# A change to a kernel

A Trainium2 kernel in Tile for eight cores. Each change is traced through the code before it is run; then its result is given, and at the end why.

## The inputs

From the reference program:

~~~python
kernel_name = 'mk_flamingo_gated_d1_seqx_r4_7cbdac'
~~~

The reference program's inputs, by name, type and shape, before any split over the cores:

~~~text
x: bfloat16 [4, 512, 256]
ctx_512: bfloat16 [4, 512, 128]
g_xattn: bfloat16 [1]
g_ffn: bfloat16 [1]
L0_xattn_Wk: bfloat16 [256, 256]
L0_xattn_bk: bfloat16 [256]
L0_xattn_Wq: bfloat16 [256, 256]
L0_xattn_bq: bfloat16 [256]
L0_xattn_Wv: bfloat16 [256, 256]
L0_xattn_bv: bfloat16 [256]
L0_xattn_Wck: bfloat16 [128, 256]
L0_xattn_bck: bfloat16 [256]
L0_xattn_Wcq: bfloat16 [256, 256]
L0_xattn_bcq: bfloat16 [256]
L0_xattn_Wcv: bfloat16 [128, 256]
L0_xattn_bcv: bfloat16 [256]
L0_xattn_Wp: bfloat16 [256, 256]
L0_xattn_bp: bfloat16 [256]
L0_ffn_router_w: bfloat16 [8, 256]
L0_ffn_w1: bfloat16 [8, 256, 512]
L0_ffn_w2: bfloat16 [8, 512, 256]
~~~

## The kernel

This version passes the check below.

~~~python
import numpy as np
import concourse.bass as bass
import concourse.tile as tile
from concourse import mybir
from concourse.kernels.custom_comms.mesh import tile_mesh_allgather_device
F32 = mybir.dt.float32
BF16 = mybir.dt.bfloat16
U32 = mybir.dt.uint32
ACTF = mybir.ActivationFunctionType
ALU = mybir.AluOpType
GROUPS = [list(range(8))]
def input_shard_spec():
    b = ("core_a", "core_b")
    return {"x": (b, None, None), "ctx_512": (b, None, None)}
def _consts():
    m = np.zeros((2, 128, 64), np.float32)
    for p in range(2):
        k = np.arange(128)[:, None]
        i = np.arange(64)[None, :]
        m[p] = (k <= 2 * i + p).astype(np.float32)
    m = np.concatenate([m, m], axis=2)
    ev = np.zeros((128, 2), np.float32)
    r = np.arange(128)
    ev[:, 0] = ((r // 16) % 2 == 0)
    ev[:, 1] = ((r // 16) % 2 == 1)
    io = np.tile(np.arange(8, dtype=np.float32)[None], (128, 1))
    misc = np.concatenate([ev, io, np.eye(128, dtype=np.float32)], axis=1)
    return m, misc
def kernel(tc, ins, outs):
    nc = tc.nc
    out = outs[0]
    pid = nc.partition_id()
    par = pid % 2
    mask_np, misc_np = _consts()
    mask_d = nc.inline_tensor(mask_np)
    misc_d = nc.inline_tensor(misc_np)
    x, ctx = ins["x"], ins["ctx_512"]
    W = {k[len("L0_xattn_"):]: v for k, v in ins.items() if k.startswith("L0_xattn_")}
    rw, w1, w2 = ins["L0_ffn_router_w"], ins["L0_ffn_w1"], ins["L0_ffn_w2"]
    from contextlib import ExitStack
    with ExitStack() as es:
        cst = es.enter_context(tc.tile_pool(name="cst", bufs=1))
        wk = es.enter_context(tc.tile_pool(name="wk", bufs=2))
        psA = es.enter_context(tc.tile_pool(name="psA", bufs=1, space=bass.MemoryType.PSUM))
        def T(shape, dt, name):
            return cst.tile(shape, dt, name=name)
        def WT(shape, dt, tag, bufs=2):
            return wk.tile(shape, dt, tag=tag, name=tag, bufs=bufs)
        pools = {}
        def PS():
            return pools["S"].tile([128, 2, 512], F32, tag="s", name="s")
        acc = psA.tile([128, 512], F32, name="acc")
        msc = psA.tile([128, 512], F32, name="msc")
        def PM(dt=F32):
            return msc if dt == F32 else msc.bitcast(dt)
        xs = T([128, 4, 256], BF16, "xs")
        xv = x[0].rearrange("(t p) c -> p t c", p=128)
        misc = T([128, 138], F32, "misc")
        cs = T([128, 4, 128], BF16, "cs")
        nc.sync.dma_start(xs[:, 0:2, :], xv[:, 0:2, :])
        nc.scalar.dma_start(misc[:], misc_d[:, :])
        nc.sync.dma_start(cs[:], ctx[0].rearrange("(t p) c -> p t c", p=128))
        eyef = misc[:, 10:138]
        wt, bt = {}, {}
        def loadw(n, eng):
            kk = W[n].shape[0] // 128
            t = T([128, kk, 256], BF16, "w_" + n)
            eng.dma_start(t[:], W[n].rearrange("(k p) o -> p k o", p=128))
            wt[n] = t
        def loadb(n, eng):
            t = T([128, 2], BF16, "b_" + n)
            eng.dma_start(t[:], W[n].rearrange("(c p) -> p c", p=128))
            bt[n] = t
        neghalf = T([128, 4], F32, "neghalf")
        gx = T([128, 2], BF16, "gx")
        nc.gpsimd.memset(neghalf[:], -0.5)
        for n in ("bcq", "bck", "bq", "bk"):
            loadb(n, nc.gpsimd)
        for i, n in enumerate(("g_xattn", "g_ffn")):
            nc.gpsimd.dma_start(gx[:, i:i + 1], ins[n][None, :].broadcast_to([128, 1]))
        loadw("Wck", nc.scalar)
        nc.sync.dma_start(xs[:, 2:4, :], xv[:, 2:4, :])
        loadw("Wcq", nc.sync)
        loadw("Wcv", nc.sync)
        loadw("Wk", nc.sync)
        loadw("Wq", nc.sync)
        loadw("Wv", nc.sync)
        loadw("Wp", nc.sync)
        xq = T([128, 2, 256], BF16, "xq")
        xqv = x[0].rearrange("(t i two) c -> i t two c", t=2, two=2)
        eyeb = T([128, 128], BF16, "eyeb")
        nc.vector.tensor_copy(eyeb[:], eyef)
        st = T([128, 4, 6], F32, "st")
        mv = T([128, 4, 2], F32, "mv")
        rs = T([128, 4], F32, "rs")
        rst = T([128, 4], F32, "rst")
        xn = T([128, 4, 256], BF16, "xn")
        xnT = T([128, 2, 512], BF16, "xnT")
        def ln1_stats(t):
            nc.vector.bn_stats(st[:, t, :], xs[:, t, :])
            nc.vector.bn_aggr(mv[:, t, :], st[:, t, :])
        def ln1_rstd(h):
            sl = slice(2 * h, 2 * h + 2)
            nc.vector.tensor_scalar(rs[:, sl], mv[:, sl, 1], 1e-5, None, ALU.add)
            nc.gpsimd.tensor_tensor(rst[:, sl], rs[:, sl], neghalf[:, sl], ALU.pow)
        def ln1_apply(t):
            nc.vector.tensor_scalar(xn[:, t, :], xs[:, t, :], mv[:, t, 0:1], rst[:, t:t + 1],
                                    ALU.subtract, ALU.mult)
        def ln1_T(h, pt):
            pt = pt.bitcast(BF16)[:, 0:512].rearrange("p (k f) -> p k f", k=2)
            for k in range(2):
                for t in range(2):
                    nc.tensor.transpose(pt[:, k, t * 128:(t + 1) * 128],
                                        xn[:, 2 * h + t, k * 128:(k + 1) * 128], eyeb[:])
            nc.vector.tensor_copy(xnT[:, :, h * 256:(h + 1) * 256], pt)
        xnq = xnT.rearrange("c k (i two) -> c k i two", two=2)
        kcT = T([128, 2, 512], BF16, "kcT")
        kT = T([128, 2, 512], BF16, "kT")
        qcm = T([128, 2, 2, 256], BF16, "qcm")
        qm = T([128, 2, 2, 256], BF16, "qm")
        va = {n: T([128, 4, 16, 17], BF16, "va_" + n) for n in ("v", "cv")}
        bf = {n: T([128, 2], F32, "bf_" + n) for n in ("bcq", "bck", "bq", "bk")}
        ev2 = T([128, 2, 256], BF16, "ev2")
        cT = T([128, 512], BF16, "cT")
        def mm_k(n, src, kk, c, k0, kn, pk):
            for k in range(kk):
                rhs = src[:, k, k0:k0 + kn] if kk == 2 else src[:, k0:k0 + kn]
                nc.tensor.matmul(pk, lhsT=wt[n][:, k, c * 128:(c + 1) * 128], rhs=rhs,
                                 start=(k == 0), stop=(k == kk - 1))
        def mm_q(n, c, q0, qn, pq):
            for k in range(2):
                nc.tensor.matmul(pq, lhsT=wt[n][:, k, c * 128:(c + 1) * 128],
                                 rhs=xnq[:, k, q0:q0 + qn, bass.ds(par, 1)],
                                 start=(k == 0), stop=(k == 1))
        def ev_q(bias, dst, c, q0, qn, pq):
            nc.vector.scalar_tensor_tensor(dst[:, c, :, q0:q0 + qn], pq[:, None, :].broadcast_to([128, 2, qn]),
                                           bias[:, c:c + 1], ev2[:, :, 0:qn], ALU.add, ALU.mult)
        def mm_v(n, src, kk, t0, pv):
            for d in range(2):
                for k in range(kk):
                    sl = slice((t0 + d) * 128, (t0 + d + 1) * 128)
                    nc.tensor.matmul(pv[:, d * 256:(d + 1) * 256], lhsT=src[:, k, sl] if kk == 2 else src[:, sl],
                                     rhs=wt[n][:, k, :], start=(k == 0), stop=(k == kk - 1))
        def vsplit(pv):
            return pv.rearrange("p (t h d) -> p t h d", t=2, d=16)
        ps0 = [T([128, 4, 256], BF16, f"p0_{i}") for i in range(4)]
        ps1 = [T([128, 2, 512], BF16, f"p1_{i}") for i in range(4)]
        pcs = [T([128, 2, 512], BF16, f"pc_{i}") for i in range(4)]
        mask = T([128, 1, 128], BF16, "mask")
        class Unit:
            pass
        def heads2(u):
            c, i = divmod(u, 4)
            ha = 8 * c + (0, 4, 1, 5)[i]
            return ha, ha + 2
        def mk(kind, t, u):
            U = Unit()
            U.kind, U.t, U.u = kind, t, u
            if kind == "c":
                U.heads = heads2(u)
                U.ksrc, U.qsrc, U.v = kcT, qcm, "cv"
                U.blocks = [(j, j * 128, t * 128, 128, j * 128) for j in range(4)]
                U.P = pcs[u % 4]
            elif t == 0:
                U.heads = tuple(4 * u + d for d in range(4))
                U.ksrc, U.qsrc, U.v = kT, qm, "v"
                U.blocks = [(1, 0, 64, 64, 0), (0, 64, 0, 128, 128)]
                U.P = ps0[u % 4]
            else:
                U.heads = heads2(u)
                U.ksrc, U.qsrc, U.v = kT, qm, "v"
                U.blocks = [(3, 0, 192, 64, 0), (2, 64, 128, 128, 128), (0, 192, 128, 128, 256),
                            (1, 320, 128, 128, 384)]
                U.P = ps1[u % 4]
            return U
        def S_ops(U):
            if not hasattr(U, "s"):
                U.s = PS()
            nh = len(U.heads)
            res = []
            for b in range(2):
                ops = []
                hs = U.heads[b:b + 1] if nh == 2 else U.heads[2 * b:2 * b + 2]
                for d, h in enumerate(hs):
                    c, hh = divmod(h, 8)
                    s, eo = divmod(hh, 2)
                    for (j, o, q0, qn, _) in U.blocks:
                        base = o + d * 256
                        ops.append((U.s[:, b, base:base + qn],
                                    U.ksrc[32 * s:32 * s + 32, c, j * 128:(j + 1) * 128],
                                    U.qsrc[32 * s:32 * s + 32, c, eo, q0:q0 + qn]))
                res.append(ops)
            return res
        def S_emit(us):
            lists = []
            for U in us:
                lists += S_ops(U)
            n = max(len(l) for l in lists)
            for i in range(n):
                for l in lists:
                    if i < len(l):
                        nc.tensor.matmul(l[i][0], lhsT=l[i][1], rhs=l[i][2], start=True, stop=True)
        def E_emit(U, last=False):
            if U.kind == "c":
                nc.scalar.activation(U.P[:], U.s[:], ACTF.Exp, scale=0.25)
                return
            if U.t == 0:
                nc.scalar.activation(U.P[:, :, 64:256],
                                     U.s.rearrange("p b (d f) -> p (b d) f", f=256)[:, :, 0:192],
                                     ACTF.Exp, scale=0.25)
                n = 4
            else:
                nc.scalar.activation(U.P[:, :, 64:512], U.s[:, :, 0:448], ACTF.Exp, scale=0.25)
                n = 2
            eng = nc.vector if U.t == 0 or last else nc.gpsimd
            eng.tensor_tensor(U.P[:, :, 64:192], U.P[:, :, 64:192],
                                             mask[:].broadcast_to([128, n, 128]), ALU.mult)
        def PV_emit(U):
            for d, h in enumerate(U.heads):
                n = len(U.blocks)
                for i, (j, _, _, _, po) in enumerate(U.blocks):
                    o = U.a0 + (h % 8) * 17
                    nc.tensor.matmul(acc[:, o:o + 17], lhsT=U.P[:, d, po:po + 128],
                                     rhs=va[U.v][:, j, h, :], start=(i == 0), stop=(i == n - 1))
        def norm(a0, hf, dst):
            av = acc[:, a0:a0 + 136].rearrange("p (h d) -> p h d", d=17)
            r = WT([128, 8, 1], F32, "rden")
            nc.vector.reciprocal(r[:], av[:, :, 16:17])
            nc.vector.tensor_tensor(dst[:, hf * 128:hf * 128 + 128].rearrange("p (h d) -> p h d", d=16),
                                    av[:, :, 0:16], r[:].broadcast_to([128, 8, 16]), ALU.mult)
        st2 = T([128, 2, 6], F32, "st2")
        mv2 = T([128, 2, 2], F32, "mv2")
        x1 = T([128, 2, 256], F32, "x1")
        gates = T([128, 2, 8], F32, "gates")
        x2T = T([128, 2, 2, 128], BF16, "x2T")
        ycT = T([128, 2, 2, 128], BF16, "ycT")
        hpre = T([128, 8, 512], BF16, "hpre")
        tg = T([128, 2], F32, "tg")
        bvs = T([128, 2], F32, "bvs")
        xres = T([128, 2, 256], F32, "xres")
        rwT = T([128, 2, 8], F32, "rwT")
        bpb = T([128, 256], BF16, "bpb")
        rws = T([8, 256], BF16, "rws")
        yN = {(k, t): T([128, 256], BF16, f"yN{k}{t}") for k in "cs" for t in range(2)}
        yT = T([128, 2, 2, 128], BF16, "yT")
        def cross_T(t):
            py = PM(BF16)[:, 0:256].rearrange("p (k f) -> p k f", k=2)
            for k in range(2):
                nc.tensor.transpose(py[:, k, :], yN["c", t][:, k * 128:(k + 1) * 128], eyeb[:])
            for k in range(2):
                nc.vector.tensor_scalar(ycT[:, t, k, :], py[:, k, :], bvs[:, k:k + 1], None, ALU.add)
        def self_T(t, k):
            py = PM(BF16)[:, 0:128]
            nc.tensor.transpose(py, yN["s", t][:, k * 128:(k + 1) * 128], eyeb[:])
            nc.vector.tensor_tensor(yT[:, t, k, :], py, ycT[:, t, k, :], ALU.add)
        xn2 = T([128, 2, 256], F32, "xn2")
        x2f = T([128, 2, 2, 128], F32, "x2f")
        def mid_p(t):
            pa = PM()[:, 0:256]
            for k in range(2):
                nc.tensor.matmul(pa, lhsT=yT[:, t, k, :], rhs=wt["Wp"][:, k, :], start=(k == 0), stop=(k == 1))
            nc.vector.scalar_tensor_tensor(x1[:, t, :], pa, tg[:, 0:1], xres[:, t, :], ALU.mult, ALU.add)
            nc.vector.bn_stats(st2[:, t, :], x1[:, t, :])
            nc.vector.bn_aggr(mv2[:, t, :], st2[:, t, :])
            r0 = WT([128, 2], F32, "r0")
            nc.vector.tensor_scalar(r0[:, 0:1], mv2[:, t, 1:2], 1e-5, None, ALU.add)
            nc.gpsimd.tensor_tensor(r0[:, 1:2], r0[:, 0:1], neghalf[:, 0:1], ALU.pow)
            nc.vector.tensor_scalar(xn2[:, t, :], x1[:, t, :], mv2[:, t, 0:1], r0[:, 1:2], ALU.subtract, ALU.mult)
        def mid_T(t):
            px = PM()[:, 0:256].rearrange("p (k f) -> p k f", k=2)
            for k in range(2):
                nc.tensor.transpose(px[:, k, :], xn2[:, t, k * 128:(k + 1) * 128], eyef)
            nc.vector.tensor_copy(x2T[:, t, :, :], px)
            nc.vector.tensor_copy(x2f[:, t, :, :], px)
        def router(t):
            pl = PM()[:, 0:8]
            for k in range(2):
                nc.tensor.matmul(pl, lhsT=x2f[:, t, k, :], rhs=rwT[:, k, :], start=(k == 0), stop=(k == 1))
            lg = WT([128, 8], F32, "lg")
            nc.vector.tensor_copy(lg[:], pl)
            mx = WT([128, 8], F32, "mx")
            ix = WT([128, 8], U32, "ix")
            nc.vector.max_with_indices(mx[:], ix[:], lg[:])
            ixf = WT([128, 2], F32, "ixf")
            nc.vector.tensor_copy(ixf[:], ix[:, 0:2])
            d = WT([128, 4], F32, "d")
            nc.vector.tensor_tensor(d[:, 0:1], mx[:, 0:1], mx[:, 1:2], ALU.subtract)
            return ixf, d
        def router_b(t, ixf, d):
            nc.scalar.activation(d[:, 1:2], d[:, 0:1], ACTF.Tanh, scale=0.5)
            hg = WT([128, 2], F32, "hg")
            nc.vector.tensor_scalar(hg[:, 0:1], d[:, 1:2], 0.5, 0.5, ALU.mult, ALU.add)
            nc.vector.tensor_scalar(hg[:, 1:2], d[:, 1:2], -0.5, 0.5, ALU.mult, ALU.add)
            nc.vector.tensor_scalar(hg[:], hg[:], tg[:, 1:2], None, ALU.mult)
            gb = WT([128, 2, 8], F32, "gb")
            for s in range(2):
                nc.vector.tensor_scalar(gb[:, s, :], misc[:, 2:10], ixf[:, s:s + 1], hg[:, s:s + 1],
                                        ALU.is_equal, ALU.mult)
            nc.vector.tensor_tensor(gates[:, t, :], gb[:, 0, :], gb[:, 1, :], ALU.add)
        def w1_mm(t, e, ph):
            for f in range(4):
                for k in range(2):
                    nc.tensor.matmul(ph[:, f * 128:(f + 1) * 128],
                                     lhsT=w1s[e][:, k, f * 128:(f + 1) * 128], rhs=x2T[:, t, k, :],
                                     start=(k == 0), stop=(k == 1))
        def w2_mm(e, hT, po, c0=0, cn=256):
            for f in range(4):
                nc.tensor.matmul(po, lhsT=hT[:, f * 128:(f + 1) * 128], rhs=w2s[e][:, f, c0:c0 + cn],
                                 start=(f == 0), stop=(f == 3))
        o_t = [T([128, 256], BF16, f"o{t}") for t in range(2)]
        ya = [[T([128, 256], F32, f"ya{t}_{i}") for i in range(2)] for t in range(2)]
        yacc = {}
        def comb(t, e, po, c0=0, cn=256):
            sl = slice(c0, c0 + cn)
            src = yacc.get((t, c0), x1[:, t, sl])
            dst = o_t[t][:, sl] if e == 7 else ya[t][e % 2][:, sl]
            nc.vector.scalar_tensor_tensor(dst, po, gates[:, t, e:e + 1], src, ALU.mult, ALU.add)
            yacc[t, c0] = dst
        every = [T([128, 8, 256], BF16, f"every{t}") for t in range(2)]
        def send(t, n, c0=0, cn=256):
            tile_mesh_allgather_device(tc, every[t][:, :, c0:c0 + cn], o_t[t][:, c0:c0 + cn], "R p f -> S p R f",
                                       replica_groups=GROUPS, stream=n)
            if c0 + cn == 256:
                ov = out.rearrange("b (t i p) c -> t i b (p c)", t=2, p=2)
                nc.sync.dma_start(ov[t], every[t].rearrange("i (b p) c -> i b (p c)", p=2))
        ET = mybir.EngineType
        with tc.manual_schedule(engines={ET.Activation, ET.PE, ET.DVE, ET.Pool}):
            psP = tc.tile_pool(name="psP", bufs=6, space=bass.MemoryType.PSUM)
            pp = psP.__enter__()
            def PP():
                return pp.tile([128, 512], F32, tag="pp", name="pp")
            nc.scalar.preload_act_table(ACTF.Exp)
            ln1_stats(0)
            ln1_stats(1)
            ln1_rstd(0)
            nc.gpsimd.tensor_copy(ev2[:], misc[:, 0:2, None].broadcast_to([128, 2, 256]))
            for n in ("bck", "bcq", "bq", "bk"):
                nc.vector.tensor_copy(bf[n][:], bt[n][:])
            pt = PP().bitcast(BF16)[:, 0:512]
            for t in range(4):
                nc.tensor.transpose(pt[:, t * 128:(t + 1) * 128], cs[:, t, :], eyeb[:])
            nc.scalar.copy(cT[:], pt)
            for c in range(2):
                pk = PP()
                mm_k("Wck", cT, 1, c, 0, 512, pk[:])
                nc.scalar.activation(kcT[:, c, :], pk[:], ACTF.Identity, bias=bf["bck"][:, c:c + 1])
            ln1_stats(2)
            ln1_apply(0)
            ln1_apply(1)
            ln1_stats(3)
            ln1_rstd(1)
            ln1_T(0, PP())
            for t in (0, 2):
                pv = PP()
                mm_v("Wcv", cT, 1, t, pv)
                nc.scalar.copy(va["cv"][:, t:t + 2, :, 0:16], vsplit(pv))
            for c in range(2):
                pq = PP()
                mm_q("Wcq", c, 0, 128, pq[:, 0:128])
                ev_q(bf["bcq"], qcm, c, 0, 128, pq[:, 0:128])
            ln1_apply(2)
            ln1_apply(3)
            w1s, w2s = [], []
            for e in range(8):
                a = T([128, 2, 512], BF16, f"w1_{e}")
                if e == 0:
                    nc.vector.memset(a[0:1, 0, 0:1], 0.0)
                nc.sync.dma_start(a[:], w1[e].rearrange("(k p) f -> p k f", p=128))
                w1s.append(a)
            for e in range(8):
                b = T([128, 4, 256], BF16, f"w2_{e}")
                nc.sync.dma_start(b[:], w2[e].rearrange("(k p) f -> p k f", p=128))
                w2s.append(b)
            nc.gpsimd.dma_start(mask[:], mask_d[bass.ds(par, 1), :, :].rearrange("o p f -> p o f"))
            nc.gpsimd.dma_start(xq[:], xqv[:, :, bass.ds(par, 1), :].rearrange("i t o c -> i t (o c)"))
            nc.gpsimd.memset(va["cv"][:, :, :, 16:17], 1.0)
            loadb("bv", nc.gpsimd)
            loadb("bcv", nc.gpsimd)
            nc.gpsimd.dma_start(bpb[:], W["bp"][None, :].broadcast_to([128, 256]))
            nc.gpsimd.dma_start(rws[:], rw[:, :])
            nc.gpsimd.memset(va["v"][:, :, :, 16:17], 1.0)
            for t_ in ps0 + ps1:
                nc.gpsimd.memset(t_[:, :, 0:64], 0.0)
            psP.__exit__(None, None, None)
            pools["S"] = es.enter_context(tc.tile_pool(name="psS", bufs=3, space=bass.MemoryType.PSUM,
                                                       reuse_waits="tile"))
            order = [("c", 0, range(8)), ("s", 0, range(4)), ("c", 1, range(8)), ("s", 1, range(8))]
            abase = {("c", 0, 0): 0, ("c", 0, 1): 136, ("s", 0, 0): 272, ("s", 0, 1): 0, ("c", 1, 0): 136,
                     ("c", 1, 1): 272, ("s", 1, 0): 0, ("s", 1, 1): 136}
            units = []
            for kind, t, us in order:
                n = 4 if (kind, t) == ("s", 0) else 8
                for u in us:
                    U = mk(kind, t, u)
                    U.hf = u // (n // 2)
                    U.end = u % (n // 2) == n // 2 - 1
                    U.a0 = abase[kind, t, U.hf]
                    units.append(U)
            N = len(units)
            S_emit(units[0:2])
            def f_v(t):
                pv = PM()
                mm_v("Wv", xnT, 2, t, pv)
                nc.vector.tensor_copy(va["v"][:, t:t + 2, :, 0:16], vsplit(pv))
            def f_k(c):
                pk = PM()
                mm_k("Wk", xnT, 2, c, 0, 512, pk[:])
                nc.vector.tensor_scalar(kT[:, c, :], pk[:], bf["bk"][:, c:c + 1], None, ALU.add)
            def f_q(c):
                pq = PM()[:, 0:256]
                mm_q("Wq", c, 0, 256, pq)
                ev_q(bf["bq"], qm, c, 0, 256, pq)
            def f_qc1(c):
                pq = PM()[:, 0:128]
                mm_q("Wcq", c, 128, 128, pq)
                ev_q(bf["bcq"], qcm, c, 128, 128, pq)
            def f_res():
                nc.scalar.activation(tg[:], gx[:], ACTF.Tanh)
                nc.vector.tensor_tensor(bvs[:], bt["bv"][:], bt["bcv"][:], ALU.add)
                bps = T([128, 256], F32, "bps")
                nc.vector.tensor_scalar(bps[:], bpb[:], tg[:, 0:1], None, ALU.mult)
                for t in range(2):
                    nc.vector.tensor_tensor(xres[:, t, :], xq[:, t, :], bps[:], ALU.add)
            def f_rw():
                prw = PM(BF16)[:, 0:16].rearrange("p (k e) -> p k e", k=2)
                for k in range(2):
                    nc.tensor.transpose(prw[:, k, :], rws[:, k * 128:(k + 1) * 128], eyeb[0:8, 0:8])
                nc.vector.tensor_copy(rwT[:], prw)
            rt = {}
            def f_ra(t):
                rt[t] = router(t)
            def f_rb(t):
                router_b(t, *rt[t])
            def f_w1(e):
                ph = PM()
                w1_mm(0, e, ph)
                nc.vector.tensor_copy(hpre[:, e, :], ph[:])
            L = lambda f, *a: (lambda: f(*a))
            NW = 4
            fills = {
                0: ([], [L(f_k, 0)]),
                1: ([L(f_q, 0)], []),
                2: ([L(f_k, 1)], []),
                3: ([L(f_q, 1)], [L(f_v, 0)]),
                4: ([L(f_v, 2)], [L(f_qc1, 0)]),
                5: ([L(f_res)], [L(f_qc1, 1)]),
                6: ([L(cross_T, 0)], [L(self_T, 0, 0)]),
                7: ([L(self_T, 0, 1)], [L(mid_p, 0)]),
                8: ([], [L(f_rw)]),
                9: ([L(mid_T, 0)], []),
                10: ([L(f_w1, 0)], [L(f_ra, 0)]),
                11: ([L(cross_T, 1)], [L(f_w1, 1)]),
                12: ([L(f_rb, 0)], [L(f_w1, 2)]),
                13: ([], [L(self_T, 1, 0)]),
            }
            def PV(i):
                U = units[i]
                PV_emit(U)
                if U.end:
                    norm(U.a0, U.hf, yN[U.kind, U.t])
            units[2].s = PS()
            ln1_T(1, units[2].s[:, 0, :])
            for i in range(0, N, 2):
                before, after = fills[i // 2]
                E_emit(units[i])
                for f in before:
                    f()
                if i > 1:
                    PV(i - 2)
                E_emit(units[i + 1], i + 2 == N)
                if i + 2 < N:
                    S_emit(units[i + 2:i + 4])
                if i > 0:
                    PV(i - 1)
                for f in after:
                    f()
            PV(N - 2)
            PV(N - 1)
            f_w1(3)
            hT = {}
            for e in range(0, NW, 2):
                h = WT([128, 2, 512], BF16, "hT0", 4)
                nc.scalar.activation(h[:], hpre[:, e:e + 2, :], ACTF.Gelu)
                hT[0, e], hT[0, e + 1] = h[:, 0, :], h[:, 1, :]
            pos = {}
            def w2pair(t, e):
                pos[t, e] = PS()
                for d in range(2):
                    w2_mm(e + d, hT[t, e + d], pos[t, e][:, d, 0:256])
            def combs(t, e):
                for d in range(2):
                    comb(t, e + d, pos[t, e][:, d, 0:256])
            phs = {}
            def w1one(t, e):
                if e % 2 == 0:
                    phs[t] = PS()
                w1_mm(t, e, phs[t][:, e % 2, :])
            def gelu(t, e):
                h = WT([128, 2, 512], BF16, "hT%d" % t, 4)
                nc.scalar.activation(h[:], phs[t][:], ACTF.Gelu)
                hT[t, e], hT[t, e + 1] = h[:, 0, :], h[:, 1, :]
            def w1pair(t, e):
                w1one(t, e)
                w1one(t, e + 1)
                gelu(t, e)
            def w2half(e, hf):
                pos[1, e] = PS()
                for d in range(2):
                    w2_mm(e + d, hT[1, e + d], pos[1, e][:, d, 0:128], hf * 128, 128)
            def combh(e, hf):
                for d in range(2):
                    comb(1, e + d, pos[1, e][:, d, 0:128], hf * 128, 128)
            self_T(1, 1)
            w1one(0, 4)
            mid_p(1)
            w1one(0, 5)
            gelu(0, 4)
            w1pair(0, 6)
            mid_T(1)
            w2pair(0, 0)
            combs(0, 0)
            w1pair(1, 0)
            f_ra(1)
            w2pair(0, 2)
            combs(0, 2)
            w1pair(1, 2)
            f_rb(1)
            w2pair(0, 4)
            combs(0, 4)
            w2pair(0, 6)
            combs(0, 6)
            send(0, 0)
            w1pair(1, 4)
            w2half(0, 0)
            combh(0, 0)
            w1pair(1, 6)
            w2half(2, 0)
            combh(2, 0)
            w2half(4, 0)
            combh(4, 0)
            w2half(6, 0)
            combh(6, 0)
            send(1, 1, 0, 128)
            for e in (0, 2, 4, 6):
                w2half(e, 1)
                combh(e, 1)
            send(1, 2, 128, 128)
~~~

## The check

Each version is built for the chip and then run in the instruction-level simulator with its race detector on. The run must end, and the outputs must be finite and agree with the reference within bounds. A version can fail by a data race, a semaphore race, a deadlock, NaN or inf, wrong values, a read of memory that it has not written, or a refusal by the build. The simulator fills memory that was never written with NaN and refuses most reads of bytes that still belong to an earlier tile. Tile gives a tile its slot at its first write; tiles of one tag take their slots in the order in which the code first writes them, while other ready work may be reordered; a deadlock over slots is found when the kernel is built.

## Change 1, to the kernel above

~~~diff
--- before.py
+++ after.py
@@ -76,8 +76,6 @@
         nc.gpsimd.memset(neghalf[:], -0.5)
         for n in ("bcq", "bck", "bq", "bk"):
             loadb(n, nc.gpsimd)
-        for i, n in enumerate(("g_xattn", "g_ffn")):
-            nc.gpsimd.dma_start(gx[:, i:i + 1], ins[n][None, :].broadcast_to([128, 1]))
         loadw("Wck", nc.scalar)
         nc.sync.dma_start(xs[:, 2:4, :], xv[:, 2:4, :])
         loadw("Wcq", nc.sync)
@@ -212,7 +210,7 @@
             else:
                 nc.scalar.activation(U.P[:, :, 64:512], U.s[:, :, 0:448], ACTF.Exp, scale=0.25)
                 n = 2
-            eng = nc.vector if U.t == 0 or last else nc.gpsimd
+            eng = nc.vector if U.t == 0 or U.u > 5 else nc.gpsimd
             eng.tensor_tensor(U.P[:, :, 64:192], U.P[:, :, 64:192],
                                              mask[:].broadcast_to([128, n, 128]), ALU.mult)
         def PV_emit(U):
@@ -243,14 +241,14 @@
         rws = T([8, 256], BF16, "rws")
         yN = {(k, t): T([128, 256], BF16, f"yN{k}{t}") for k in "cs" for t in range(2)}
         yT = T([128, 2, 2, 128], BF16, "yT")
-        def cross_T(t):
-            py = PM(BF16)[:, 0:256].rearrange("p (k f) -> p k f", k=2)
+        def cross_T(t, ps):
+            py = ps.bitcast(BF16)[:, 0:256].rearrange("p (k f) -> p k f", k=2)
             for k in range(2):
                 nc.tensor.transpose(py[:, k, :], yN["c", t][:, k * 128:(k + 1) * 128], eyeb[:])
             for k in range(2):
                 nc.vector.tensor_scalar(ycT[:, t, k, :], py[:, k, :], bvs[:, k:k + 1], None, ALU.add)
-        def self_T(t, k):
-            py = PM(BF16)[:, 0:128]
+        def self_T(t, k, ps):
+            py = ps.bitcast(BF16)[:, 0:128]
             nc.tensor.transpose(py, yN["s", t][:, k * 128:(k + 1) * 128], eyeb[:])
             nc.vector.tensor_tensor(yT[:, t, k, :], py, ycT[:, t, k, :], ALU.add)
         xn2 = T([128, 2, 256], F32, "xn2")
@@ -334,7 +332,7 @@
             ln1_stats(1)
             ln1_rstd(0)
             nc.gpsimd.tensor_copy(ev2[:], misc[:, 0:2, None].broadcast_to([128, 2, 256]))
-            for n in ("bck", "bcq", "bq", "bk"):
+            for n in ("bck", "bcq"):
                 nc.vector.tensor_copy(bf[n][:], bt[n][:])
             pt = PP().bitcast(BF16)[:, 0:512]
             for t in range(4):
@@ -344,20 +342,24 @@
                 pk = PP()
                 mm_k("Wck", cT, 1, c, 0, 512, pk[:])
                 nc.scalar.activation(kcT[:, c, :], pk[:], ACTF.Identity, bias=bf["bck"][:, c:c + 1])
-            ln1_stats(2)
-            ln1_apply(0)
-            ln1_apply(1)
-            ln1_stats(3)
-            ln1_rstd(1)
-            ln1_T(0, PP())
-            for t in (0, 2):
+            def vc(t):
                 pv = PP()
                 mm_v("Wcv", cT, 1, t, pv)
                 nc.scalar.copy(va["cv"][:, t:t + 2, :, 0:16], vsplit(pv))
+            ln1_apply(0)
+            ln1_apply(1)
+            ln1_stats(2)
+            ln1_T(0, PP())
+            vc(0)
+            ln1_stats(3)
+            ln1_rstd(1)
             for c in range(2):
                 pq = PP()
                 mm_q("Wcq", c, 0, 128, pq[:, 0:128])
                 ev_q(bf["bcq"], qcm, c, 0, 128, pq[:, 0:128])
+            vc(2)
+            for n in ("bq", "bk"):
+                nc.vector.tensor_copy(bf[n][:], bt[n][:])
             ln1_apply(2)
             ln1_apply(3)
             w1s, w2s = [], []
@@ -374,6 +376,8 @@
             nc.gpsimd.dma_start(mask[:], mask_d[bass.ds(par, 1), :, :].rearrange("o p f -> p o f"))
             nc.gpsimd.dma_start(xq[:], xqv[:, :, bass.ds(par, 1), :].rearrange("i t o c -> i t (o c)"))
             nc.gpsimd.memset(va["cv"][:, :, :, 16:17], 1.0)
+            for i, n in enumerate(("g_xattn", "g_ffn")):
+                nc.gpsimd.dma_start(gx[:, i:i + 1], ins[n][None, :].broadcast_to([128, 1]))
             loadb("bv", nc.gpsimd)
             loadb("bcv", nc.gpsimd)
             nc.gpsimd.dma_start(bpb[:], W["bp"][None, :].broadcast_to([128, 256]))
@@ -402,18 +406,19 @@
                 pv = PM()
                 mm_v("Wv", xnT, 2, t, pv)
                 nc.vector.tensor_copy(va["v"][:, t:t + 2, :, 0:16], vsplit(pv))
-            def f_k(c):
-                pk = PM()
-                mm_k("Wk", xnT, 2, c, 0, 512, pk[:])
-                nc.vector.tensor_scalar(kT[:, c, :], pk[:], bf["bk"][:, c:c + 1], None, ALU.add)
-            def f_q(c):
-                pq = PM()[:, 0:256]
-                mm_q("Wq", c, 0, 256, pq)
-                ev_q(bf["bq"], qm, c, 0, 256, pq)
-            def f_qc1(c):
-                pq = PM()[:, 0:128]
-                mm_q("Wcq", c, 128, 128, pq)
-                ev_q(bf["bcq"], qcm, c, 128, 128, pq)
+            def f_k(h):
+                pk = PM().rearrange("p (c f) -> p c f", c=2)
+                for c in range(2):
+                    mm_k("Wk", xnT, 2, c, h * 256, 256, pk[:, c, :])
+                for c in range(2):
+                    nc.vector.tensor_scalar(kT[:, c, h * 256:h * 256 + 256], pk[:, c, :], bf["bk"][:, c:c + 1],
+                                            None, ALU.add)
+            def f_q(n, dst, h):
+                pq = PM()[:, 0:256].rearrange("p (c f) -> p c f", c=2)
+                for c in range(2):
+                    mm_q("W" + n[1:], c, h * 128, 128, pq[:, c, :])
+                for c in range(2):
+                    ev_q(bf[n], dst, c, h * 128, 128, pq[:, c, :])
             def f_res():
                 nc.scalar.activation(tg[:], gx[:], ACTF.Tanh)
                 nc.vector.tensor_tensor(bvs[:], bt["bv"][:], bt["bcv"][:], ALU.add)
@@ -422,7 +427,7 @@
                 for t in range(2):
                     nc.vector.tensor_tensor(xres[:, t, :], xq[:, t, :], bps[:], ALU.add)
             def f_rw():
-                prw = PM(BF16)[:, 0:16].rearrange("p (k e) -> p k e", k=2)
+                prw = scratch().bitcast(BF16)[:, 0:16].rearrange("p (k e) -> p k e", k=2)
                 for k in range(2):
                     nc.tensor.transpose(prw[:, k, :], rws[:, k * 128:(k + 1) * 128], eyeb[0:8, 0:8])
                 nc.vector.tensor_copy(rwT[:], prw)
@@ -436,47 +441,59 @@
                 w1_mm(0, e, ph)
                 nc.vector.tensor_copy(hpre[:, e, :], ph[:])
             L = lambda f, *a: (lambda: f(*a))
-            NW = 4
+            NW = 2
+            cur = [0]
+            def scratch():
+                if cur[0] + 2 < N:
+                    U = units[cur[0] + 2]
+                    if not hasattr(U, "s"):
+                        U.s = PS()
+                    return U.s[:, 0, :]
+                return PS()[:, 0, :]
+            def f_ct(t):
+                cross_T(t, scratch())
+            def f_st(t, k):
+                self_T(t, k, scratch())
             fills = {
                 0: ([], [L(f_k, 0)]),
-                1: ([L(f_q, 0)], []),
-                2: ([L(f_k, 1)], []),
-                3: ([L(f_q, 1)], [L(f_v, 0)]),
-                4: ([L(f_v, 2)], [L(f_qc1, 0)]),
-                5: ([L(f_res)], [L(f_qc1, 1)]),
-                6: ([L(cross_T, 0)], [L(self_T, 0, 0)]),
-                7: ([L(self_T, 0, 1)], [L(mid_p, 0)]),
-                8: ([], [L(f_rw)]),
-                9: ([L(mid_T, 0)], []),
-                10: ([L(f_w1, 0)], [L(f_ra, 0)]),
-                11: ([L(cross_T, 1)], [L(f_w1, 1)]),
-                12: ([L(f_rb, 0)], [L(f_w1, 2)]),
-                13: ([], [L(self_T, 1, 0)]),
+                1: ([], [L(f_q, "bq", qm, 0)]),
+                2: ([], [L(ln1_T, 1, msc)]),
+                3: ([], [L(f_v, 0)]),
+                4: ([L(f_rw)], [L(f_q, "bcq", qcm, 1)]),
+                5: ([L(f_ct, 0)], [L(f_q, "bq", qm, 1)]),
+                6: ([L(f_st, 0, 0)], [L(f_k, 1)]),
+                7: ([L(f_st, 0, 1)], [L(mid_p, 0)]),
+                8: ([], [L(f_v, 2)]),
+                9: ([], [L(mid_T, 0)]),
+                10: ([], [L(f_w1, 0)]),
+                11: ([L(f_ct, 1)], [L(f_w1, 1)]),
+                12: ([], [L(f_ra, 0)]),
+                13: ([L(f_st, 1, 0)], []),
             }
             def PV(i):
                 U = units[i]
                 PV_emit(U)
                 if U.end:
                     norm(U.a0, U.hf, yN[U.kind, U.t])
-            units[2].s = PS()
-            ln1_T(1, units[2].s[:, 0, :])
             for i in range(0, N, 2):
+                cur[0] = i
                 before, after = fills[i // 2]
                 E_emit(units[i])
                 for f in before:
                     f()
                 if i > 1:
                     PV(i - 2)
-                E_emit(units[i + 1], i + 2 == N)
+                E_emit(units[i + 1])
                 if i + 2 < N:
                     S_emit(units[i + 2:i + 4])
                 if i > 0:
                     PV(i - 1)
                 for f in after:
                     f()
+                if i == 8:
+                    f_res()
             PV(N - 2)
             PV(N - 1)
-            f_w1(3)
             hT = {}
             for e in range(0, NW, 2):
                 h = WT([128, 2, 512], BF16, "hT0", 4)
@@ -510,11 +527,13 @@
             def combh(e, hf):
                 for d in range(2):
                     comb(1, e + d, pos[1, e][:, d, 0:128], hf * 128, 128)
-            self_T(1, 1)
-            w1one(0, 4)
+            w1one(0, 2)
+            self_T(1, 1, msc)
+            w1one(0, 3)
+            gelu(0, 2)
             mid_p(1)
-            w1one(0, 5)
-            gelu(0, 4)
+            f_rb(0)
+            w1pair(0, 4)
             w1pair(0, 6)
             mid_T(1)
             w2pair(0, 0)
~~~

### Trace

1. The diff, hunk by hunk.
 - The `gx` loads leave the early gpsimd queue. A later hunk puts them after the `va["cv"]` ones memset.
 - Mask multiply engine: `U.t == 0 or U.u > 5` replaces `last`.
 - `cross_T` and `self_T` take a PSUM argument `ps` in place of `PM`.
 - `bf` copies: bck and bcq stay early; bq and bk move after `vc(2)`.
 - Prologue reorder: `vc(t)` wraps the Wcv step; stats, apply and rstd calls move; pool tag `pp`.
 - `f_k(h)` and `f_q(n, dst, h)` cover both c for one column half, in `msc`; `f_qc1` goes.
 - `f_rw` uses `scratch()`; `scratch`, `cur`, `f_ct`, `f_st` are new (tag `s`); NW becomes 2; the `fills` table is rewritten; `ln1_T(1)` goes to `msc`; `f_res` runs at i == 8; `f_w1(3)` goes.
 - Tail: `w1one(0, 2)`, `self_T(1, 1, msc)`, `w1one(0, 3)`, `gelu(0, 2)`, `f_rb(0)`, `w1pair(0, 4)`.

2. `gx`. Its only reader is `nc.scalar.activation(tg[:], gx[:], ACTF.Tanh)` in `f_res`, inside the unit loop. Both DMAs precede that loop, so the write precedes the read in traced order and Tile makes the wait. Closed.

3. Mask engine. Units 26 and 27 (kind s, t = 1, u = 6, 7) now use VectorE. Operands are `U.P` and `mask`, both SBUF, all 128 partitions, with n = 2 matching the two heads of `U.P[:, :, 64:192]`. Both inputs start in quadrant 0, so the Trainium skill's VectorE hang clause for inputs in different quadrants does not apply. `last` keeps its default, so `E_emit(units[i + 1])` is a valid call.

4. Prologue order. `ln1_rstd(0)` precedes `ln1_apply(0)` and `(1)`; `ln1_T(0, PP())` reads xn 0 and 1 after them. `ln1_stats(2)` and `(3)` both precede `ln1_rstd(1)`, which precedes `ln1_apply(2)` and `(3)`. `mm_q("Wcq", c, 0, 128, ...)` reads xnT columns 2i + par, at most 255, which are written. `ev_q` needs `bf["bcq"]` and `ev2`, both earlier. `vc` needs `cT`, earlier.
 Tag `pp`, first writes in order: pt, pk, pk, ln1_T, vc(0), pq, pq, vc(2). That is eight tiles on six slots. The seventh waits for the copy to `cT`, the eighth for the first kcT activation; both are earlier on ACT. No cycle.

5. bq and bk. `nc.vector.tensor_copy(bf[n][:], bt[n][:])` still comes before the loop, and the first reader is `f_k(0)` at i = 0. Closed.

6. Shapes and groups of `f_k` and `f_q`. `f_k(h)`: `msc` splits into two 256-column halves; `mm_k(..., h * 256, 256, pk[:, c, :])` has rhs 256 wide and output 256 wide. Could the `start` of c = 1 damage c = 0? By the Trainium skill's PSUM page, first_mm clears bits and not data over the bank, and the c = 0 group has already issued its k = 1 stop matmul. Its sum stands. `f_q` uses `"W" + n[1:]`, giving Wq and Wcq, both loaded; `pq[:, c, :]` is [128, 128], and `ev_q` broadcasts it to [128, 2, 128].

7. Producers against consumers. Units: c0 = 0..7, s0 = 8..11, c1 = 12..19, s1 = 20..27. In iteration i, S of i+2 and i+3 is emitted, PV(i-2) before it, PV(i-1) after it.
 - s0 scores first appear at i = 6 and need kT columns 0..255 (`f_k` 0, i = 0) and qm 0..127 (i = 2). Present.
 - `ln1_T(1, msc)` at i = 4 writes xnT 256..511 before `f_q("bcq", qcm, 1)` at i = 8, `f_q("bq", qm, 1)` at 10, `f_k(1)` at 12 and `f_v(2)` at 16.
 - c1 scores start at i = 10 and need qcm 128..255, done at i = 8. s1 scores start at i = 18 and need kT and qm halves done at 12 and 10.
 - PV(8) at i = 10 needs `f_v(0)`, i = 6. PV(20) at i = 22 needs `f_v(2)`, i = 16.
 Every read follows its write.

8. The chain after attention. yN["c", 0] finishes with PV(7) at i = 8; `f_res` writes `bvs` at the end of i = 8; `f_ct(0)` at i = 10 reads both. yN["s", 0] half 0 finishes at PV(9) in i = 10, read at i = 12; half 1 at PV(11) in i = 12, read at i = 14. `mid_p(0)` follows at the end of i = 14, `mid_T(0)` at 18, `f_w1(0)` at 20, `f_w1(1)` at 22, `f_ra(0)` at 24, with `rwT` written at i = 8.
 yN["c", 1] finishes at PV(19) in i = 20, read at 22. yN["s", 1] half 0 ends at PV(23) in i = 24; `f_st(1, 0)` is at i = 26.

9. Scratch slots. Tag `s` has three slots. At i = 8, `scratch()` gives units[10] its tile. Units 8 and 9 hold two slots; the third was unit 7's, whose `E_emit` ran at i = 6. So the transposes of `f_rw` need no later instruction. Then `S_emit(units[10:12])` finds `U.s` set through `hasattr` and reuses it; unit 11 takes unit 8's slot, and E(8) is already emitted. First writes go 10, 11, the order of the code. The same pattern holds for units 12, 14, 16 and 24.
 At i = 26, cur + 2 = 28 is not below N = 28, so `PS()[:, 0, :]` makes a new tile. Units 26 and 27 hold two slots, and the third was unit 25's, exponentiated at i = 24. The later `phs[0]` comes fourth and takes unit 26's slot, already read. Is there a slot cycle? None found.

10. Can scratch bytes reach the softmax, or can PE row tiles meet in one bank? The transposes put bf16 into bank 0 of `U.s`, VectorE reads it, then score matmuls overwrite the same words. Those matmuls must wait for the VectorE read, which waits for the transposes, so no transpose is in flight when a 32-row score matmul begins there. Every score matmul has `start=True`, and t = 0 covers columns 0..191 of each 256, t = 1 covers 0..447, cross covers 512, exactly what `E_emit` reads. No stale word survives into a read. Outputs of 8 or 128 bf16 columns are even and aligned, as the transpose write rule on the PSUM page wants.

11. Operand forms. `ps.bitcast(BF16)` acts on a `U.s[:, 0, :]` view, or on `msc`. Both forms occur in the prior `ln1_T` and `PM`, and the dims match here: 1024 bf16 columns, sliced to 16, 128 or 256. Transposes keep bf16 in and out.

12. Tail. With NW = 2, Gelu reads `hpre[:, 0:2, :]`, written by `f_w1(0)` and `(1)`. `w1one(0, 2)` makes `phs[0]`, `w1one(0, 3)` fills its second bank, and `gelu(0, 2)` sets hT for 2 and 3. `w1pair(0, 4)` and `(0, 6)` set the rest, so `w2pair(0, 0..6)` has all eight entries. Tag `hT0` gets four tiles on four slots. `self_T(1, 1, msc)` follows PV(27). `f_rb(0)` fills `gates[:, 0, :]` before `combs(0, 0)`, and its `d` and `ixf` are consumed before `f_ra(1)`. If Tanh between Gelus needs a table load, the Trainium skill says the back end places one. Closed.

13. Weighing. No producer is late, no slot is awaited from a later instruction, and no new SBUF tile is added. The riskiest new access is the early write of the next unit's score tile by `scratch()`. It closes on `if not hasattr(U, "s")` together with `E_emit(units[i + 1])` of the previous iteration, which has already freed the slot. The forecast is a pass.

Verdict before the run: it passes the check (chance of passing: 90 in 100).

### Result

The version passed the check.

## Why change 1 passed

A near version read memory that it had not written, or went out of bounds:

~~~text
concourse.bass_interp.WorkerFailure: Worker process crashed during simulation: 1 (exit code 1), 2 (exit code 1), 3 (exit code 1), 4 (exit code 1), 5 (exit code 1), 6 (exit code 1), 7 (exit code 1), 8 (exit code 1)
Worker 1 raised RuntimeError: Attempt to read data for sbuf tensor xnT_154 (id: 29) accessed memory that's uninitialized
(The other workers' errors are in this exception's `raised`, and on stderr.)
~~~

From that version to this one:

~~~diff
--- before.py
+++ after.py
@@ -458,7 +458,7 @@
                 0: ([], [L(f_k, 0)]),
                 1: ([], [L(f_q, "bq", qm, 0)]),
-                2: ([], [L(f_v, 0)]),
-                3: ([], [L(f_q, "bcq", qcm, 1)]),
-                4: ([L(f_rw)], [L(ln1_T, 1, msc)]),
+                2: ([], [L(ln1_T, 1, msc)]),
+                3: ([], [L(f_v, 0)]),
+                4: ([L(f_rw)], [L(f_q, "bcq", qcm, 1)]),
                 5: ([L(f_ct, 0)], [L(f_q, "bq", qm, 1)]),
                 6: ([L(f_st, 0, 0)], [L(f_k, 1)]),
~~~

The place that could most easily have broken is the transpose of the second half of `xnT`. The change removes `ln1_T(1, units[2].s[:, 0, :])` from before the loop and makes it a fill, so each reader of columns 256..511 must now come after it in the table.

Here `2: ([], [L(ln1_T, 1, msc)])` runs at i = 4. The readers follow: `f_q("bcq", qcm, 1)` at i = 8, `f_q("bq", qm, 1)` at 10, `f_k(1)` at 12 and `f_v(2)` at 16. The other fills up to i = 6 (`f_k(0)`, `f_q("bq", qm, 0)`, `f_v(0)`) touch only columns 0..255, which the prologue's `ln1_T(0, PP())` wrote.

The near version had `3: ([], [L(f_q, "bcq", qcm, 1)])` before `4: ([L(f_rw)], [L(ln1_T, 1, msc)])`. So `mm_q` read `xnq[:, k, 128:256, ...]`, that is, columns from 256 up, at i = 6 with nothing written there. The message names `xnT_154` as uninitialized. It does not name the instruction, but `f_q("bcq", qcm, 1)` is the only entry of that table that reads columns 256..511 before `ln1_T(1, msc)`.

The rule is the check's: a version can fail by a read of memory that it has not written. Tile orders a read after writes already traced; it cannot supply a later one. In the kernel before the change, the removed `ln1_T(1, ...)` before the loop protected these reads.

The trace in hindsight. Step 7 decided it: "`ln1_T(1, msc)` at i = 4 writes xnT 256..511 before `f_q("bcq", qcm, 1)` at i = 8". This is the order that the near version broke. Recounted, its trips hold, as do step 4's eight `pp` tiles and step 9's three slots. In step 3 only unit 26 changes engine: `last` had already put unit 27 on VectorE. Step 13 ranked the `scratch()` tile as the riskiest access, while the near version failed on the fill order; that is a ranking, and step 7 had closed it. The pass settles the slot order of step 9 at the build and, for the simulator, the reuse of score banks in step 10. Behaviour on the chip is not run.

To carry over. When a producer that ran before a loop becomes an entry in a table of fills, list every entry that reads its columns and check that each comes after it in issue order, by column range and not by tile name.
